# A change to a kernel

A Trainium2 kernel in raw Bass. Each change is traced through the code before it is run; then its result is given, and at the end why.

## The inputs

From the reference program:

~~~python
kernel_name = 'mk_early_fusion_d2_tok_img256_r4_885d6a'
~~~

The reference program's inputs, by name, type and shape:

~~~text
x: float32 [32, 3, 224, 224]
txt: float32 [32, 77, 64]
L0_tok_W: float32 [64, 768]
L0_tok_b: float32 [64]
L0_attn_Lambda_re: float32 [64]
L0_attn_Lambda_im: float32 [64]
L0_attn_P_re: float32 [64]
L0_attn_P_im: float32 [64]
L0_attn_Q_re: float32 [64]
L0_attn_Q_im: float32 [64]
L0_attn_B_re: float32 [64]
L0_attn_B_im: float32 [64]
L0_attn_C_re: float32 [64, 64]
L0_attn_C_im: float32 [64, 64]
L0_attn_step: float32 [1]
L0_attn_D: float32 [1]
L0_attn_W_fc: float32 [64, 64]
L0_attn_b_fc: float32 [64]
L0_attn_ln_g: float32 [64]
L0_attn_ln_b: float32 [64]
L0_ffn_router_w: float32 [8, 64]
L0_ffn_w1: float32 [8, 682, 64]
L0_ffn_w2: float32 [8, 64, 682]
L0_ffn_w3: float32 [8, 682, 64]
L1_attn_w_itr_att: float32 [192]
L1_attn_w1: float32 [128, 64]
L1_attn_w2: float32 [128, 64]
L1_attn_w3: float32 [128, 64]
L1_attn_b1: float32 [64]
L1_attn_b2: float32 [64]
L1_attn_b3: float32 [64]
L1_ffn_Wq_pk: float32 [64, 512]
L1_ffn_pk_keys: float32 [2, 64, 8, 32]
L1_ffn_Wq: float32 [64, 512]
L1_ffn_keys_table: float32 [32768, 64]
L1_ffn_values_table: float32 [32768, 64]
L1_ffn_Wo: float32 [512, 64]
~~~

## The kernel

This version passes the check below. Parts that the changes do not touch are left out, as marked.

~~~python
from contextlib import ExitStack
import concourse.bass as bass
from concourse import mybir
from concourse.alu_op_type import AluOpType as ALU
F32 = mybir.dt.float32
F32R = mybir.dt.float32r
ACT = mybir.ActivationFunctionType
AX = mybir.AxisListType
NB = 32
C = 64
NIMG = 196
TOK = 273
NTXT = TOK - NIMG
CP = 91
# ... lines 15 to 21 stand in the diff
        self.nc, self.stage, self.ctx, self.sems = nc, stage, ExitStack(), []
    def __enter__(self):
        return self
    def __exit__(self, *a):
        done = self.ctx.__exit__(*a)
        self.nc.clear_and_free_semaphores(self.sems)
        self.nc.all_engine_barrier()
        return done
    def sb(self, name, shape, dt=F32):
        return self.ctx.enter_context(self.nc.sbuf_tensor(f"{self.stage}_{name}", shape, dt))
    def ps(self, name, shape, dt=F32):
        return self.ctx.enter_context(self.nc.psum_tensor(f"{self.stage}_{name}", shape, dt))
    def sem(self, name):
        self.sems.append(self.nc.alloc_semaphore(name=f"{self.stage}_{name}"))
        return self.sems[-1]
    def pool_dma_sem(self, name):
        return self.program.enter_context(self.nc.semaphore(f"{self.stage}_{name}"))
    def block(self):
        return self.ctx.enter_context(self.nc.Block())
class Chain:
    def __init__(self, eng, sem, i=0, per=0):
        self.eng, self.sem, self.i, self.per, self.n = eng, sem, i, per, 0
    def step(self, ins):
        self.n += 1
        ins.then_inc(self.sem, 1)
    def sync(self):
        self.eng.wait_ge(self.sem, self.i * self.per + self.n)
    def link(self, ins):
        self.step(ins)
        self.sync()
    def close(self):
        assert self.n == self.per, (self.n, self.per)
class Norm:
    STEPS = 11
    def __init__(self, nc, m, held, name="norm"):
        self.nc, self.held = nc, held
        self.stats = m.sb(f"{name}_stats", [CP, 2, CH, 6])
        self.mv = m.sb(f"{name}_mv", [CP, 2, CH, 2])
# ... lines 60 to 65 stand in the diff
        ch.sync()
        ch.eng.sem_inc(self.held, 1)
        for c in range(CH):
            ch.step(nc.vector.bn_aggr(mv[:, c, :], stats[:, c, :]))
# ... lines 70 to 75 stand in the diff
            ch.step(nc.vector.tensor_scalar(out[:, c, :], x[:, c, :], mv[:, c, 0:1], mv[:, c, 1:2],
                                            ALU.subtract, ALU.mult))
        ch.sync()
    def scalar(self, act, j, s):
        act.wait_ge(self.var_ready, s + 1)
        sd = self.mv[:, j, :, 1]
        self.nc.scalar.activation(sd, sd, ACT.Sqrt).then_inc(self.root_ready, 1)
def stage_tokens(nc, d):
    with Mem(nc, "tok") as m:
# ... lines 85 to 88 left out
        ident = m.sb("ident", [128, 128])
        h = m.sb("h", [CP, 2, CH, C])
        xn = m.sb("xn", [CP, 2, CH, C])
        xT = m.sb("xT", [C, 2, TOK])
        ps_h = [m.ps(f"ps_h{j}", [C, 512]) for j in range(2)]
        ps_t = [m.ps(f"ps_t{j}", [CP, CH, C]) for j in range(2)]
        ps_x = [m.ps(f"ps_x{j}", [C, 512]) for j in range(2)]
        held = m.sem("held")
        weights_in = m.sem("weights_in")
# ... lines 98 to 102 left out
        h_ready = m.sem("h_ready")
        normed = m.sem("normed")
        x_turned = m.sem("x_turned")
        xT_ready = m.sem("xT_ready")
        stored = [m.pool_dma_sem(f"stored{j}") for j in range(2)]
        out_free = m.sem("out_free")
        dve = m.sem("dve")
        norm = Norm(nc, m, held)
        block = m.block()
        @block.sync
        def _(sp):
            sp.dma_start(w[:], d["tokW"]).then_inc(weights_in, 16)
            sp.dma_start(b[:], d["tokb"]).then_inc(weights_in, 16)
            sp.dma_start(ident[:], d["ident"]).then_inc(weights_in, 16)
            with sp.Fori(0, NB // 2) as i:
                for j in range(2):
                    s = i * 2 + j
                    sp.wait_ge(h_turned, s + 1)
                    sp.dma_start(xp[:, j], d["patches"][s]).then_inc(pixels_in[j], 16)
                    sp.dma_start(hT[:, j, NIMG:TOK], d["txtT"][s]).then_inc(text_in[j], 16)
# ... lines 123 to 153 left out
        def _(act):
# ... lines 155 to 158 left out
            with act.Fori(0, NB // 2) as i:
                for j in range(2):
                    act.wait_ge(embedded, i * 2 + j + 1)
                    act.wait_ge(h_turned, i * 2 + j + 1)
                    nc.scalar.activation(hT[:, j, 0:NIMG], ps_h[j][:, 0:NIMG], ACT.Identity,
                                         bias=b[:, 0:1]).then_inc(hT_ready, 1)
# ... lines 165 to 174 left out
        def _(v):
            with v.Fori(0, NB // 2) as i:
                ch = Chain(v, dve, i, 2 * Norm.STEPS)
                for j in range(2):
                    v.wait_ge(h_ready, i * 2 + j + 3)
                    v.wait_ge(out_free, i * 2 + j + 1)
                    v.wait_ge(x_turned, i * 2 + j + 1)
                    norm.vector(ch, h[:, j], xn[:, j], j, i * 2 + j)
                    v.sem_inc(normed, 1)
                ch.close()
# ... lines 185 to 201 left out
def stage_ssm_kernel(nc, d):
    with Mem(nc, "ssm") as m:
# ... lines 204 to 213 left out
        R = m.sb("R", [128, 2, 2, C + 1])
# ... lines 215 to 219 left out
        ps = [m.ps(f"ps{c}", [CP, 512]) for c in range(CH)]
        psk = m.ps("psk", [C, 512])
        loaded, sums, turned, done, stored, dve = (m.sem(n) for n in
# ... lines 223 to 225 left out
        block = m.block()
        @block.sync
        def _(sp):
            for t, n in ((par, "par"), (cq, "cq"), (tanr, "tanr"), (tanc, "tanc"), (dft, "dft")):
                sp.dma_start(t[:], d[n]).then_inc(loaded, 16)
            sp.wait_ge(done, 1)
            sp.dma_start(d["krev"], kr[:]).then_inc(stored, 16)
            sp.wait_ge(stored, 16)
        @block.vector
        def _(v):
            ch = Chain(v, dve)
            tt, ts, stt = nc.vector.tensor_tensor, nc.vector.tensor_scalar, nc.vector.scalar_tensor_tensor
# ... lines 238 to 318 left out
def stage_conv(nc, d):
    with Mem(nc, "conv") as m:
        G = 8
# ... lines 322 to 325 left out
        ps = [m.ps(f"ps{j}", [NB, 512]) for j in range(8)]
        x_in = m.sem("x_in")
        toep_in = [m.sem(f"toep_in{g}") for g in range(NG)]
        summed, taken, stored = m.sem("summed"), m.sem("taken"), [m.pool_dma_sem(f"stored{j}") for j in range(2)]
        block = m.block()
        krev = d["krev"]
        @block.sync
        def _(sp):
            sp.dma_start(x[:], d["xn"].rearrange("b p c e -> p b c e")).then_inc(x_in, 16)
            for g in range(NG):
                src = krev[g * G:(g + 1) * G, 0:TOK]
                src = bass.AP(tensor=src.tensor, offset=src.offset,
                              ap=[[1, CP], [TOK + CP, G], [1, TOK]])
                sp.dma_start(toep[:, g * G:(g + 1) * G, :], src).then_inc(toep_in[g], 16)
# ... lines 340 to 352 left out
        def _(act):
            for h in range(C):
                g, k = h // G, h % G
                act.wait_ge(summed, h + 1)
                if k == 0 and g >= 2:
                    act.wait_ge(stored[g % 2], g // 2 * 16)
                nc.scalar.activation(y[:, g % 2, k, :], ps[h % 8][:, 0:TOK][:, ::-1], ACT.Copy).then_inc(taken, 1)
        @block.gpsimd
        def _(g_):
            for g in range(NG):
                g_.wait_ge(taken, (g + 1) * G)
                g_.dma_start(d["conv"][:, g * G:(g + 1) * G, :], y[:, g % 2]).then_inc(stored[g % 2], 16)
            for j in range(2):
                g_.wait_ge(stored[j], NG // 2 * 16)
class Tail:
    def __init__(self, nc, m, d, held, ident, names):
        self.nc, self.d, self.held, self.ident, self.names = nc, d, held, ident, names
        self.h = m.sb("new_h", [CP, 2, CH, C])
        self.x = m.sb("new_x", [CP, 2, CH, C])
        self.xT = m.sb("new_xT", [C, 2, TOK])
        self.ps = m.ps("ps_new_xT", [C, 512])
        self.h_ready = m.sem("new_h_ready")
        self.normed = m.sem("normed")
        self.x_turned = m.sem("x_turned")
        self.xT_ready = m.sem("xT_ready")
        self.stored = [m.pool_dma_sem(f"stored{j}") for j in range(2)]
        self.out_free = m.sem("out_free")
        self.norm = Norm(nc, m, held)
    def vector_begin(self, v, s):
        v.wait_ge(self.out_free, s + 1)
        v.wait_ge(self.x_turned, s + 1)
    def vector(self, ch, j, s):
        ch.eng.sem_inc(self.h_ready, 1)
        self.norm.vector(ch, self.h[:, j], self.x[:, j], j, s)
        ch.eng.sem_inc(self.normed, 1)
    def tensor_start(self, pe):
        pe.sem_inc(self.x_turned, 2)
    def tensor(self, pe, j, s):
        pe.wait_ge(self.normed, s + 1)
        pe.wait_ge(self.xT_ready, s + 1)
        pe.sem_inc(self.held, 1)
        for c in range(CH):
            last = self.nc.tensor.transpose(self.ps[:, c * CP:(c + 1) * CP], self.x[:, j, c, :],
                                            self.ident[0:CP, 0:CP])
        last.then_inc(self.x_turned, 1)
    def scalar_start(self, act):
        act.sem_inc(self.xT_ready, 1)
    def scalar(self, act, j, s):
# ... lines 401 to 424 stand in the diff
        w = m.sb("w", [C, C])
        D = m.sb("D", [C, 1])
        rows = m.sb("rows", [CP, 3, CH, C])
        hin = m.sb("hin", [CP, 2, CH, C])
        xin = m.sb("xin", [CP, 2, CH, C])
        xT = m.sb("xT", [C, 2, TOK])
# ... lines 431 to 436 left out
        ps = [m.ps(f"ps_fc{j}", [CP, CH, C]) for j in range(2)]
        held = m.sem("held")
        weights_in = m.sem("weights_in")
        loaded = [m.sem(f"loaded{j}") for j in range(2)]
        taken = m.sem("taken")
# ... lines 442 to 444 left out
        tail = Tail(nc, m, d, held, ident, ("h1", None, "x1T"))
        inner = Norm(nc, m, held, "inner")
        block = m.block()
        @block.sync
        def _(sp):
            for a, n in ((ident, "ident"), (w, "fcT"), (D, "skipD"), (rows, "mix_rows")):
                sp.dma_start(a[:], d[n]).then_inc(weights_in, 16)
            with sp.Fori(0, NB // 2) as i:
                for j in range(2):
                    s = i * 2 + j
                    sp.wait_ge(taken, s + 1)
                    sp.dma_start(hin[:, j], d["h0"][s]).then_inc(loaded[j], 16)
                    sp.dma_start(xin[:, j], d["xn"][s]).then_inc(loaded[j], 16)
                    sp.dma_start(xT[:, j], d["xnT"][s]).then_inc(loaded[j], 16)
                    sp.dma_start(cv[:, j], d["conv"][s]).then_inc(loaded[j], 16)
        @block.vector
        def _(v):
            v.sem_inc(taken, 2)
            v.wait_ge(weights_in, 64)
            with v.Fori(0, NB // 2) as i:
# ... lines 465 to 476 left out
                for j in range(2):
# ... lines 478 to 484 left out
                    v.sem_inc(taken, 1)
# ... lines 486 to 505 left out
        def _(pe):
            tail.tensor_start(pe)
            pe.wait_ge(weights_in, 64)
            with pe.Fori(0, NB // 2) as i:
                for j in range(2):
                    pe.wait_ge(y1_ready, i * 2 + j + 3)
                    pe.sem_inc(held, 1)
                    for c in range(CH):
                        last = nc.tensor.matmul(ps[j][:, c, :], y1[:, j, c * CP:(c + 1) * CP], w[:],
                                                start=True, stop=True)
                    last.then_inc(fc_done, 1)
                for j in range(2):
                    tail.tensor(pe, j, i * 2 + j)
        @block.gpsimd
        def _(g):
            tail.gpsimd(g)
E = 8
# ... lines 523 to 734 stand in the diff
        ident = m.sb("ident", [128, 128])
        mix = m.sb("mix", [K1, K1])
        wtop = m.sb("wtop", [K1, 3 * C])
        wbot = m.sb("wbot", [C, 3 * C])
        xT = m.sb("xT", [K1, 2, TOK])
        x = m.sb("x", [CP, 2, CH, C])
        hin = m.sb("hin", [CP, 2, CH, C])
# ... lines 742 to 744 left out
        ex = m.sb("ex", [CP, 2, CH, TOK])
# ... lines 746 to 753 left out
        held = m.sem("held")
        weights_in = m.sem("weights_in")
        loaded = [m.sem(f"loaded{j}") for j in range(2)]
# ... lines 757 to 761 left out
        tail = Tail(nc, m, d, held, ident, ("h3", None, "x3T"))
        block = m.block()
        @block.sync
        def _(sp):
            for a, n in ((ident, "ident"), (mix, "pair_mix"), (wtop, "pair_top"), (wbot, "pair_bot")):
                sp.dma_start(a[:], d[n]).then_inc(weights_in, 16)
            with sp.Fori(0, NB // 2) as i:
                for j in range(2):
                    s = i * 2 + j
                    sp.wait_ge(taken, s + 1)
                    sp.dma_start(xT[0:C, j], d["x2T"][s]).then_inc(loaded[j], 16)
                    sp.dma_start(x[:, j], d["x2"][s]).then_inc(loaded[j], 16)
                    sp.dma_start(hin[:, j], d["h2"][s]).then_inc(loaded[j], 16)
# ... lines 775 to 813 left out
        def _(act):
# ... lines 815 to 817 left out
            with act.Fori(0, NB // 2) as i:
                for j in range(2):
# ... lines 820 to 823 left out
                    for c in range(CH):
                        last = nc.scalar.activation(ex[:, j, c, :], psA[c][:, 0:TOK], ACT.Exp,
                                                    bias=mx[:, j, c:c + 1], accum_out=sm[:, j, c:c + 1])
# ... lines 827 to 842 left out
        def _(v):
            tt, ts = nc.vector.tensor_tensor, nc.vector.tensor_scalar
# ... lines 845 to 877 left out
        def _(g):
            tail.gpsimd(g)
HEADS = 8
NK = 64
# ... lines 882 to 890 left out
def stage_keys(nc, d):
    with Mem(nc, "keys") as m:
        wq = m.sb("wq", [DK, 2, HEADS, C])
        keys = m.sb("keys", [DK, 2, HEADS, NK])
        both = m.sb("both", [C, HEADS, 2, NK])
        proj = m.sb("proj", [128, HEADS, 128])
        raw = m.sb("raw", [128, 2, NT4, 128])
        new = m.sb("new", [128, 2, NT4, 128])
        ps = [m.ps(f"ps{k}", [C, 4, 2, NK]) for k in range(2)]
        pst = [m.ps(f"pst{k}", [128, 4, 128]) for k in range(4)]
        loaded, done, copied, stored, scaled = (m.sem(n) for n in ("loaded", "done", "copied", "stored", "scaled"))
        raw_in = [m.sem(f"raw_in{j}") for j in range(2)]
        new_out = [m.sem(f"new_out{j}") for j in range(2)]
        projected = m.sem("projected")
        taken = [m.sem(f"taken{k}") for k in range(2)]
        stored_table = [m.pool_dma_sem(f"stored_table{j}") for j in range(2)]
        block = m.block()
# ... lines 908 to 941 left out
        def take(eng, which, copy):
            for h in range(HEADS):
                if h >= 2:
                    eng.wait_ge(new_out[h % 2], h // 2 * 16)
                for g in range(which, QUADS, 2):
                    at = h * QUADS + g
                    eng.wait_ge(projected, at + 1)
                    copy(new[:, h % 2, 4 * g:4 * g + 4], pst[at % 4][:]).then_inc(taken[which], 1)
        @block.scalar
        def _(act):
            for k in range(2):
                act.wait_ge(done, k + 1)
                nc.scalar.activation(both[:, 4 * k:4 * k + 4], ps[k][:], ACT.Copy).then_inc(copied, 1)
            take(act, 0, lambda out, in_: nc.scalar.activation(out, in_, ACT.Copy))
        @block.vector
        def _(v):
            v.wait_ge(loaded, 48)
            nc.vector.tensor_scalar(proj[0:C], proj[0:C], C ** -0.5, None, ALU.mult).then_inc(scaled, 1)
            take(v, 1, nc.vector.tensor_copy)
        @block.gpsimd
        def _(g_):
            for h in range(HEADS):
                for k in range(2):
                    g_.wait_ge(taken[k], (h + 1) * QUADS // 2)
                g_.dma_start(d["table"][h], new[:, h % 2]).then_inc(stored_table[h % 2], 16)
                g_.wait_ge(stored_table[h % 2], h // 2 * 16 + 16)
                g_.sem_inc(new_out[h % 2], 16)
def stage_memory(nc, d):
    with Mem(nc, "mem") as m:
        ident = m.sb("ident", [128, 128])
        tri = m.sb("tri", [CP, CH, TOK])
        acc = m.sb("acc", [CP, NB, CH, C])
        pick_in = m.sb("pick_in", [128, NT4 // 4, 128])
        pick = m.sb("pick", [128, NT4, 128], F32R)
# ... lines 976 to 980 left out
        S = m.sb("S", [CP, CH, 2 * NK])
# ... lines 982 to 992 left out
        RING = 4
        ex = m.sb("ex", [128, RING, TOK])
# ... lines 995 to 1007 left out
        held = m.sem("held")
        consts_in = m.sem("consts_in")
# ... lines 1010 to 1019 left out
        z_done, ex_ready, wt_ready, kv_done = (m.sem(n) for n in ("z_done", "ex_ready", "wt_ready", "kv_done"))
# ... lines 1021 to 1025 left out
        stored = m.sem("stored")
        dve_a, dve_c = m.sem("dve_a"), m.sem("dve_c")
        block = m.block()
# ... lines 1029 to 1252 left out
        def _(v):
# ... lines 1254 to 1268 left out
            chains = {}
            wide = lambda a, n: a.unsqueeze(2).broadcast_to((CP, CH, n))
# ... lines 1271 to 1409 left out
        def _(g):
            tt = nc.gpsimd.tensor_tensor
            def a_sums(u):
# ... lines 1413 to 1421 left out
                tt(cand[:, :, at + 6:at + 14], lists[:, :, 0, 8:16],
                   lists[:, :, 1, 0:1].broadcast_to((CP, CH, 8)), ALU.add).then_inc(sums_ready, 1)
            def a_shift(u):
                g.wait_ge(cut_ready, u + 1)
                tt(S[:, :, 0:NK], S[:, :, 0:NK], cut[:].unsqueeze(2).broadcast_to((CP, CH, NK)), ALU.subtract)\
                    .then_inc(cut_done, 1)
            with g.Fori(0, HEADS * NB) as u:
                a_sums(u)
                a_shift(u)
# ... lines 1431 to 1437 stand in the diff
}
def program(nc, d):
# ... lines 1440 to 1446 stand in the diff
    con = np.concatenate
    n = {k: np.asarray(v) for k, v in a.items()}
    p = n["x"].reshape(NB, 3, 14, 16, 14, 16).transpose(0, 1, 3, 5, 2, 4).reshape(NB, KT, 128, NIMG)
    two = lambda v: con([v, v])
    re_im = lambda k: con([n[k + "_re"], n[k + "_im"]])
    im_re = lambda k: con([n[k + "_im"], n[k + "_re"]])
    sign = con([np.ones(C), -np.ones(C)]).astype(np.float32)
# ... lines 1454 to 1462 left out
    out = {
# ... lines 1464 to 1471 left out
        "tanc": tan.astype(np.float32).reshape(CH, CP).T,
        "dft": dft.astype(np.float32),
    }
    row = lambda v: np.broadcast_to(v, (CP, CH, C))
    out["fcT"] = n[A + "W_fc"].T
    out["skipD"] = np.broadcast_to(n[A + "D"], (C, 1))
    out["mix_rows"] = np.stack([row(n[A + k]) for k in ("b_fc", "ln_g", "ln_b")], 1)
    F = "L0_ffn_"
# ... lines 1480 to 1488 stand in the diff
    mix[:C, C] = wi[:C]
    mix[C, :C] = wi[C:2 * C]
    mix[np.arange(C), np.arange(C)] = wi[2 * C:]
    out["pair_mix"] = mix
    w = con([n[P + k] for k in ("w1", "w2", "w3")], 1)
    bias = con([n[P + k] for k in ("b1", "b2", "b3")])
    out["pair_top"] = con([w[:C], bias[None]])
# ... lines 1496 to 1523 left out
~~~

## The check

Each version is built for the chip and then run in the instruction-level simulator with its race detector on. The run must end, and the outputs must be finite and agree with the reference within bounds. A version can fail by a data race, a semaphore race, a deadlock, NaN or inf, wrong values, a read of memory that it has not written, or a refusal by the build. The simulator fills memory that was never written with NaN and refuses most reads of bytes that still belong to an earlier tile.

## Change 1, to the kernel above

~~~diff
--- before.py
+++ after.py
@@ -15,7 +15,7 @@
 CH = 3
 KT = 6
 LN_EPS = 1e-5
-STAGE = 8
+STAGE = 9
 class Mem:
     program = None
     def __init__(self, nc, stage):
@@ -60,6 +60,9 @@
         self.var_ready = m.sem(f"{name}_var_ready")
         self.root_ready = m.sem(f"{name}_root_ready")
     def vector(self, ch, x, out, j, s):
+        self.vector_var(ch, x, j)
+        self.vector_scale(ch, x, out, j, s)
+    def vector_var(self, ch, x, j):
         nc, stats, mv = self.nc, self.stats[:, j], self.mv[:, j]
         for c in range(CH):
             ch.step(nc.vector.bn_stats(stats[:, c, :], x[:, c, :]))
@@ -70,6 +73,8 @@
         ch.sync()
         ch.link(nc.vector.tensor_scalar(mv[:, :, 1], mv[:, :, 1], LN_EPS, None, ALU.add))
         ch.eng.sem_inc(self.var_ready, 1)
+    def vector_scale(self, ch, x, out, j, s):
+        nc, mv = self.nc, self.mv[:, j]
         ch.eng.wait_ge(self.root_ready, s + 1)
         ch.link(nc.vector.reciprocal(mv[:, :, 1], mv[:, :, 1]))
         for c in range(CH):
@@ -401,24 +406,27 @@
         act.wait_ge(self.x_turned, s + 3)
         act.wait_ge(self.out_free, s + 1)
         self.nc.scalar.activation(self.xT[:, j], self.ps[:, 0:TOK], ACT.Copy).then_inc(self.xT_ready, 1)
+    def store(self, g, j, s):
+        hn, xn, xTn = self.names
+        g.wait_ge(self.normed, s + 1)
+        g.sem_inc(self.held, 1)
+        g.dma_start(self.d[hn][s], self.h[:, j]).then_inc(self.stored[j], 16)
+        if xn:
+            g.dma_start(self.d[xn][s], self.x[:, j]).then_inc(self.stored[j], 16)
+        g.wait_ge(self.xT_ready, s + 2)
+        g.sem_inc(self.held, 1)
+        g.dma_start(self.d[xTn][s], self.xT[:, j]).then_inc(self.stored[j], 16)
+    def free(self, g, j, i):
+        kinds = 3 if self.names[1] else 2
+        g.wait_ge(self.stored[j], i * (16 * kinds) + 16 * kinds)
+        g.sem_inc(self.out_free, 1)
     def gpsimd(self, g):
-        hn, xn, xTn = self.names
         g.sem_inc(self.out_free, 2)
-        kinds = 3 if xn else 2
         with g.Fori(0, NB // 2) as i:
             for j in range(2):
-                s = i * 2 + j
-                g.wait_ge(self.normed, s + 1)
-                g.sem_inc(self.held, 1)
-                g.dma_start(self.d[hn][s], self.h[:, j]).then_inc(self.stored[j], 16)
-                if xn:
-                    g.dma_start(self.d[xn][s], self.x[:, j]).then_inc(self.stored[j], 16)
-                g.wait_ge(self.xT_ready, s + 2)
-                g.sem_inc(self.held, 1)
-                g.dma_start(self.d[xTn][s], self.xT[:, j]).then_inc(self.stored[j], 16)
+                self.store(g, j, i * 2 + j)
             for j in range(2):
-                g.wait_ge(self.stored[j], i * (16 * kinds) + 16 * kinds)
-                g.sem_inc(self.out_free, 1)
+                self.free(g, j, i)
 def stage_mix(nc, d):
     with Mem(nc, "mix") as m:
         ident = m.sb("ident", [128, 128])
@@ -523,212 +531,347 @@
 HID = 682
 HT = 114
 NT = 6
+GB = 8
+def stage_gates(nc, d):
+    with Mem(nc, "gates") as m:
+        G3 = GB * CH
+        ident = m.sb("ident", [128, 128])
+        router = m.sb("router", [C, E])
+        x = m.sb("x", [C, 2, GB, TOK])
+        top = m.sb("top", [CP, G3, 8])
+        logit = m.sb("logit", [CP, G3, E])
+        ex = m.sb("ex", [CP, G3, E])
+        mask = m.sb("mask", [CP, G3, E])
+        gate = m.sb("gate", [CP, 2, G3, E])
+        s1 = m.sb("s1", [CP, G3])
+        gT = m.sb("gT", [E, 2, GB, TOK])
+        ps_l = [m.ps(f"ps_l{j}", [CP, 512]) for j in range(2)]
+        ps_t = [m.ps(f"ps_t{k}", [E, 512]) for k in range(4)]
+        held = m.sem("held")
+        consts_in = m.sem("consts_in")
+        loaded = [m.sem(f"loaded{j}") for j in range(2)]
+        routed, lifted, ex_ready, gate_ready, turned, copied, blocks_turned, dve = (m.sem(n) for n in (
+            "routed", "lifted", "ex_ready", "gate_ready", "turned", "copied", "blocks_turned", "dve"))
+        stored = [m.pool_dma_sem(f"stored{j}") for j in range(2)]
+        out_free = m.sem("out_free")
+        block = m.block()
+        @block.sync
+        def _(sp):
+            sp.dma_start(ident[:], d["ident"]).then_inc(consts_in, 16)
+            sp.dma_start(router[:], d["routerT"]).then_inc(consts_in, 16)
+            with sp.Fori(0, NB // GB // 2) as i:
+                for j in range(2):
+                    sp.wait_ge(routed, i * 2 + (j + 1))
+                    for k in range(GB):
+                        sp.dma_start(x[:, j, k], d["x1T"][i * (2 * GB) + (j * GB + k)]).then_inc(loaded[j], 16)
+        @block.tensor
+        def _(pe):
+            pe.sem_inc(routed, 2)
+            pe.wait_ge(consts_in, 32)
+            def route(b, i, j):
+                pe.wait_ge(loaded[j], i * (16 * GB) + 16 * GB)
+                pe.wait_ge(lifted, b + 1)
+                pe.sem_inc(held, 1)
+                for k in range(GB):
+                    for c in range(CH):
+                        n = k * CH + c
+                        last = nc.tensor.matmul(ps_l[j][:, n * E:(n + 1) * E], x[:, j, k, c * CP:(c + 1) * CP],
+                                                router[:], start=True, stop=True)
+                last.then_inc(routed, 1)
+            with pe.Fori(0, NB // GB // 2) as i:
+                for j in range(2):
+                    route(i * 2 + j, i, j)
+                for j in range(2):
+                    b = i * 2 + j
+                    pe.wait_ge(gate_ready, b + 1)
+                    for k in range(GB):
+                        pe.wait_ge(copied, b * GB + (k + 1))
+                        pe.sem_inc(held, 1)
+                        for c in range(CH):
+                            last = nc.tensor.transpose(ps_t[k % 4][:, c * CP:(c + 1) * CP],
+                                                       gate[:, j, k * CH + c, :], ident[0:CP, 0:CP])
+                        last.then_inc(turned, 1)
+        @block.scalar
+        def _(act):
+            act.sem_inc(copied, 4)
+            act.sem_inc(blocks_turned, 2)
+            with act.Fori(0, NB // GB // 2) as i:
+                for j in range(2):
+                    act.wait_ge(lifted, i * 2 + (j + 3))
+                    nc.scalar.activation(ex[:], logit[:], ACT.Exp).then_inc(ex_ready, 1)
+                for j in range(2):
+                    act.wait_ge(out_free, i * 2 + (j + 1))
+                    for k in range(GB):
+                        act.wait_ge(turned, i * (2 * GB) + (j * GB + k + 1))
+                        nc.scalar.activation(gT[:, j, k], ps_t[k % 4][:, 0:TOK], ACT.Copy).then_inc(copied, 1)
+                    act.sem_inc(blocks_turned, 1)
+        @block.vector
+        def _(v):
+            tt, ts = nc.vector.tensor_tensor, nc.vector.tensor_scalar
+            v.sem_inc(lifted, 2)
+            wide = lambda a: a.unsqueeze(2).broadcast_to((CP, G3, E))
+            with v.Fori(0, NB // GB // 2) as i:
+                ch = Chain(v, dve, i, 2 * (1 + G3 + 10))
+                for j in range(2):
+                    v.wait_ge(routed, i * 2 + (j + 3))
+                    ch.link(nc.vector.tensor_copy(logit[:].rearrange("p c e -> p (c e)"), ps_l[j][:, 0:G3 * E]))
+                    v.sem_inc(held, 1)
+                    for n in range(G3):
+                        ch.step(nc.vector.max(top[:, n, :], logit[:, n, :]))
+                    ch.sync()
+                    ch.link(tt(mask[:], logit[:], wide(top[:, :, 1]), ALU.is_ge))
+                    ch.link(tt(logit[:], logit[:], wide(top[:, :, 0]), ALU.subtract))
+                    v.sem_inc(lifted, 1)
+                    v.wait_ge(ex_ready, i * 2 + (j + 1))
+                    v.wait_ge(blocks_turned, i * 2 + (j + 1))
+                    ch.link(nc.vector.tensor_reduce(s1[:], ex[:], AX.X, ALU.add))
+                    ch.link(nc.vector.reciprocal(s1[:], s1[:]))
+                    ch.link(tt(ex[:], ex[:], wide(s1[:]), ALU.mult))
+                    ch.link(tt(ex[:], ex[:], mask[:], ALU.mult))
+                    ch.link(nc.vector.tensor_reduce(s1[:], ex[:], AX.X, ALU.add))
+                    ch.link(ts(s1[:], s1[:], 1e-9, None, ALU.add))
+                    ch.link(nc.vector.reciprocal(s1[:], s1[:]))
+                    ch.link(tt(gate[:, j], ex[:], wide(s1[:]), ALU.mult))
+                    v.sem_inc(gate_ready, 1)
+                ch.close()
+        @block.gpsimd
+        def _(g):
+            g.sem_inc(out_free, 2)
+            with g.Fori(0, NB // GB // 2) as i:
+                for j in range(2):
+                    for k in range(GB):
+                        g.wait_ge(copied, i * (2 * GB) + (j * GB + k + 5))
+                        g.sem_inc(held, 1)
+                        g.dma_start(d["gates"][i * (2 * GB) + (j * GB + k)].rearrange("q h t -> (q h) t"), gT[:, j, k]).then_inc(stored[j], 16)
+                for j in range(2):
+                    g.wait_ge(stored[j], i * (16 * GB) + 16 * GB)
+                    g.sem_inc(out_free, 1)
 def stage_experts(nc, d):
     with Mem(nc, "moe") as m:
+        TILES = E * NT
+        Q = E // 2
+        HALF = TILES // 2
         ident = m.sb("ident", [128, 128])
-        router = m.sb("router", [C, E])
-        pick = m.sb("pick", [E, E // 2, 128])
-        w13 = m.sb("w13", [128, E, NT * HT])
+        raw = m.sb("raw", [128, 2, NT * HT])
+        high = [m.sb(f"high{k}", [128, E, NT * HT], F32R) for k in (1, 3)]
+        low = [m.sb(f"low{k}", [128, E, NT * HT], F32R) for k in (1, 3)]
         w2 = m.sb("w2", [HT, E, NT, C])
         x = m.sb("x", [128, 2, TOK])
+        X = m.sb("X", [128, 2, TOK + 1], F32R)
         hin = m.sb("hin", [CP, 2, CH, C])
-        top = m.sb("top", [CP, CH, 8])
-        neg = m.sb("neg", [CP, CH])
-        logit = m.sb("logit", [CP, CH, E])
-        ex = m.sb("ex", [CP, CH, E])
-        gate = m.sb("gate", [CP, CH, E])
-        mask = m.sb("mask", [CP, CH, E])
-        s1 = m.sb("s1", [CP, CH])
-        gT = m.sb("gT", [E, TOK])
-        G = m.sb("G", [128, 2, TOK])
+        G = m.sb("G", [128, 2, Q, TOK])
         sg = m.sb("sg", [HT, 2, TOK])
-        hh = m.sb("hh", [HT, 2, TOK])
-        ty = m.sb("ty", [128, 2, TOK])
+        hh = m.sb("hh", [HT, 4, TOK])
+        ty = m.sb("ty", [128, TOK])
         acc = m.sb("acc", [128, 2, TOK])
         ps1 = [m.ps(f"ps1{k}", [HT, 512]) for k in range(2)]
         ps3 = [m.ps(f"ps3{k}", [HT, 512]) for k in range(2)]
-        psy = m.ps("psy", [128, 512])
+        psy = [m.ps(f"psy{k}", [128, 512]) for k in range(2)]
         psg = m.ps("psg", [128, 512])
-        psr = m.ps("psr", [128, 512])
         held = m.sem("held")
         weights_in = m.sem("weights_in")
-        loaded = [m.sem(f"loaded{j}") for j in range(2)]
-        taken = m.sem("taken")
-        names = ("routed", "logit_ready", "top_ready", "ex_ready", "gate_ready", "gate_turned", "gT_ready",
-                 "spread", "G_ready", "G_used", "up_done", "sg_ready", "hh_ready", "down_done", "y_taken",
-                 "acc_ready", "acc_turned", "acc_taken")
-        (routed, logit_ready, top_ready, ex_ready, gate_ready, gate_turned, gT_ready, spread, G_ready,
-         G_used, up_done, sg_ready, hh_ready, down_done, y_taken, acc_ready, acc_turned,
-         acc_taken) = (m.sem(n) for n in names)
-        dve = m.sem("dve")
+        raw_in = [m.sem(f"raw_in{k}") for k in range(2)]
+        x_in = [m.sem(f"x_in{j}") for j in range(2)]
+        rest_in = [m.sem(f"rest_in{j}") for j in range(2)]
+        names = ("high_ready", "split", "x_high", "X_ready", "up1_done", "up3_done", "sg_ready", "hh_ready",
+                 "down_done", "y_taken", "acc_ready", "acc_turned", "acc_taken")
+        (high_ready, split, x_high, X_ready, up1_done, up3_done, sg_ready, hh_ready, down_done, y_taken,
+         acc_ready, acc_turned, acc_taken) = (m.sem(n) for n in names)
+        dve_y, dve_t = m.sem("dve_y"), m.sem("dve_t")
         tail = Tail(nc, m, d, held, ident, ("h2", "x2", "x2T"))
         block = m.block()
-        TILES = E * NT
-        Q = E // 2
         def place(n):
             q, r = divmod(n, 2 * NT)
             return 2 * q + r % 2, r // 2
+        def samples(eng, sample, end):
+            sample(0, 0, 0, False)
+            sample(0, 1, 1, True)
+            with eng.Fori(1, NB // 2) as i:
+                for j in range(2):
+                    sample(i, j, i * 2 + j, True)
+            end(NB - 1, 1)
         @block.sync
         def _(sp):
-            for a, n in ((ident, "ident"), (router, "routerT"), (pick, "pick"), (w13, "w13"), (w2, "w2")):
-                sp.dma_start(a[:], d[n]).then_inc(weights_in, 16)
+            sp.dma_start(ident[:], d["ident"]).then_inc(weights_in, 16)
+            sp.dma_start(w2[:], d["w2"]).then_inc(weights_in, 16)
+            for e in range(E):
+                for k in range(2):
+                    if e:
+                        sp.wait_ge(split, 2 * e - 1 + k)
+                    for half in range(2):
+                        sp.dma_start(raw[half * C:half * C + C, k], d[("w1T", "w3T")[k]][:, e]).then_inc(raw_in[k], 16)
             with sp.Fori(0, NB // 2) as i:
                 for j in range(2):
                     s = i * 2 + j
-                    sp.wait_ge(taken, s + 1)
+                    sp.wait_ge(X_ready, s + 1)
                     for half in range(2):
-                        sp.dma_start(x[half * C:half * C + C, j], d["x1T"][s]).then_inc(loaded[j], 16)
-                    sp.dma_start(hin[:, j], d["h1"][s]).then_inc(loaded[j], 16)
+                        sp.dma_start(x[half * C:half * C + C, j], d["x1T"][s]).then_inc(x_in[j], 16)
+                    sp.wait_ge(acc_taken, s + 1)
+                    sp.dma_start(hin[:, j], d["h1"][s]).then_inc(rest_in[j], 16)
+                    for half in range(2):
+                        sp.dma_start(G[half * C:half * C + C, j],
+                                     d["gates"][s][:, half].unsqueeze(0).broadcast_to((C, Q, TOK)))\
+                            .then_inc(rest_in[j], 16)
         @block.tensor
         def _(pe):
             tail.tensor_start(pe)
-            pe.wait_ge(weights_in, 80)
-            with pe.Fori(0, NB // 2) as i:
-                for j in range(2):
-                    s = i * 2 + j
-                    base = s * TILES
-                    def up(n):
-                        e, t = place(n)
-                        pe.wait_ge(hh_ready, base + n + 1)
-                        cols = slice(t * HT, (t + 1) * HT)
-                        nc.tensor.matmul(ps1[n % 2][:, 0:TOK], w13[0:C, e, cols], x[0:C, j], start=True, stop=True)
-                        nc.tensor.matmul(ps3[n % 2][:, 0:TOK], w13[C:128, e, cols], x[C:128, j],
-                                         start=True, stop=True).then_inc(up_done, 1)
-                    pe.wait_ge(loaded[j], i * 48 + 48)
-                    pe.wait_ge(gT_ready, s + 1)
-                    pe.sem_inc(held, 1)
-                    for c in range(CH):
-                        last = nc.tensor.matmul(psr[0:CP, c * E:(c + 1) * E], x[0:C, j, c * CP:(c + 1) * CP],
-                                                router[:], start=True, stop=True)
-                    last.then_inc(routed, 1)
-                    up(0)
-                    for n in range(TILES):
-                        if n + 1 < TILES:
-                            up(n + 1)
-                        e, t = place(n)
-                        if n == NT:
-                            pe.wait_ge(gate_ready, s + 1)
-                            pe.sem_inc(held, 1)
-                            for c in range(CH):
-                                last = nc.tensor.transpose(psr[0:E, c * CP:(c + 1) * CP], gate[:, c, :],
-                                                           ident[0:CP, 0:CP])
-                            last.then_inc(gate_turned, 1)
-                        if n % (2 * NT) == 2 * NT - 2:
-                            pe.wait_ge(gT_ready, s + 2)
-                            pe.wait_ge(G_ready, s * Q + n // (2 * NT) + 1)
-                            pe.wait_ge(acc_taken, s + 1)
-                            nc.tensor.matmul(psg[:, 0:TOK], pick[:, n // (2 * NT), :], gT[:],
-                                             start=True, stop=True).then_inc(spread, 1)
-                        if n % (2 * NT) == 0:
-                            pe.wait_ge(y_taken, s * Q + n // (2 * NT) + 1)
-                        pe.wait_ge(hh_ready, base + n + 3)
-                        p = (e % 2) * C
-                        nc.tensor.matmul(psy[p:p + C, 0:TOK], w2[:, e, t, :], hh[:, n % 2],
-                                         start=t == 0, stop=t == NT - 1).then_inc(down_done, 1)
-                    pe.wait_ge(acc_ready, s + 1)
-                    pe.sem_inc(held, 1)
-                    for c in range(CH):
-                        last = nc.tensor.transpose(psg[0:CP, c * 128:(c + 1) * 128],
-                                                   acc[:, j, c * CP:(c + 1) * CP], ident[:, :])
-                    last.then_inc(acc_turned, 1)
-                for j in range(2):
-                    tail.tensor(pe, j, i * 2 + j)
+            pe.wait_ge(weights_in, 32)
+            pe.wait_ge(split, 2 * E)
+            def up(s, j, n):
+                e, t = place(n)
+                cols = slice(t * HT, (t + 1) * HT)
+                for k, ps, free, off in ((0, ps1, sg_ready, 1), (1, ps3, hh_ready, 3)):
+                    pe.wait_ge(free, s * TILES + (n + off))
+                    nc.tensor.matmul(ps[n % 2][:, 0:TOK + 1], high[k][:, e, cols], X[:, j], start=True, stop=False)
+                    nc.tensor.matmul(ps[n % 2][:, 0:TOK + 1], low[k][:, e, cols], X[:, j], start=False, stop=True)\
+                        .then_inc((up1_done, up3_done)[k], 1)
+            def down(s, n):
+                q = n // (2 * NT)
+                if n % (2 * NT) == 0:
+                    pe.wait_ge(y_taken, s * Q + (q + 1))
+                pe.wait_ge(hh_ready, s * TILES + (n + 6))
+                for p in range(2):
+                    e, t = place(n + p)
+                    last = nc.tensor.matmul(psy[q % 2][p * C:p * C + C, 0:TOK], w2[:, e, t, :], hh[:, (n + p) % 4],
+                                            start=t == 0, stop=t == NT - 1)
+                last.then_inc(down_done, 1)
+            def turn_sums(s, j):
+                pe.wait_ge(acc_ready, s + 1)
+                pe.wait_ge(acc_taken, s + 2)
+                pe.sem_inc(held, 1)
+                for c in range(CH):
+                    last = nc.tensor.transpose(psg[0:CP, c * 128:(c + 1) * 128],
+                                               acc[:, j, c * CP:(c + 1) * CP], ident[:, :])
+                last.then_inc(acc_turned, 1)
+            def sample(i, j, s, behind):
+                pe.wait_ge(X_ready, s + 3)
+                for n in range(0, TILES, 2):
+                    up(s, j, n)
+                    up(s, j, n + 1)
+                    if n:
+                        down(s, n - 2)
+                    elif behind:
+                        down(s - 1, TILES - 2)
+                    if behind and n == 4:
+                        turn_sums(s - 1, 1 - j)
+                    if behind and n == 24:
+                        tail.tensor(pe, 1 - j, s - 1)
+            def end(s, j):
+                down(s, TILES - 2)
+                turn_sums(s, j)
+                tail.tensor(pe, j, s)
+            samples(pe, sample, end)
         @block.scalar
         def _(act):
-            act.sem_inc(gT_ready, 1)
-            act.sem_inc(G_ready, 1)
             tail.scalar_start(act)
-            with act.Fori(0, NB // 2) as i:
-                for j in range(2):
-                    s = i * 2 + j
-                    base = s * TILES
-                    def tiles(a, b):
-                        for n in range(a, b):
-                            act.wait_ge(up_done, base + n + 1)
-                            act.wait_ge(hh_ready, base + n + 1)
-                            nc.scalar.activation(sg[:, n % 2], ps1[n % 2][:, 0:TOK], ACT.Silu)\
-                                .then_inc(sg_ready, 1)
-                    act.wait_ge(top_ready, s + 1)
-                    for c in range(CH):
-                        last = nc.scalar.activation(ex[:, c, :], logit[:, c, :], ACT.Exp,
-                                                    bias=neg[:, c:c + 1])
-                    last.then_inc(ex_ready, 1)
-                    tiles(0, NT + 1)
-                    act.wait_ge(gate_turned, s + 1)
-                    act.wait_ge(G_ready, s * Q + 1)
-                    nc.scalar.activation(gT[:], psr[0:E, 0:TOK], ACT.Copy).then_inc(gT_ready, 1)
-                    for q in range(Q):
-                        tiles(max(NT + 1, q * 2 * NT), (q + 1) * 2 * NT)
-                        act.wait_ge(spread, s * Q + q + 1)
-                        act.wait_ge(G_used, s * Q + q + 1)
-                        nc.scalar.activation(G[:, q % 2], psg[:, 0:TOK], ACT.Copy).then_inc(G_ready, 1)
-                    tail.norm.scalar(act, j, s)
-                for j in range(2):
-                    tail.scalar(act, j, i * 2 + j)
+            for e in range(E):
+                for k in range(2):
+                    act.wait_ge(raw_in[k], e * 32 + 32)
+                    nc.scalar.activation(high[k][:, e], raw[:, k], ACT.Copy).then_inc(high_ready, 1)
+            act.sem_inc(sg_ready, 2)
+            def sample(i, j, s, behind):
+                for n in range(TILES):
+                    act.wait_ge(up1_done, s * TILES + (n + 1))
+                    act.wait_ge(hh_ready, s * TILES + (n + 3))
+                    nc.scalar.activation(sg[:, n % 2], ps1[n % 2][:, 0:TOK], ACT.Silu).then_inc(sg_ready, 1)
+                    if behind and n == 14:
+                        tail.norm.scalar(act, 1 - j, s - 1)
+                    if behind and n == 27:
+                        tail.scalar(act, 1 - j, s - 1)
+            def end(s, j):
+                tail.norm.scalar(act, j, s)
+                tail.scalar(act, j, s)
+            samples(act, sample, end)
         @block.vector
         def _(v):
-            tt, ts = nc.vector.tensor_tensor, nc.vector.tensor_scalar
-            v.sem_inc(taken, 2)
-            v.sem_inc(hh_ready, 2)
-            v.sem_inc(y_taken, 1)
-            v.sem_inc(G_used, 2)
-            v.sem_inc(acc_taken, 1)
-            v.wait_ge(weights_in, 80)
-            with v.Fori(0, NB // 2) as i:
-                ch = Chain(v, dve, i, 2 * (1 + 3 + 1 + 9 + 7 + 2 + Norm.STEPS))
-                for j in range(2):
-                    s = i * 2 + j
-                    base = s * TILES
-                    def tiles(a, b):
-                        for n in range(a, b):
-                            v.wait_ge(sg_ready, base + n + 1)
-                            if n >= 2:
-                                v.wait_ge(down_done, base + n - 1)
-                            tt(hh[:, n % 2], sg[:, n % 2], ps3[n % 2][:, 0:TOK], ALU.mult).then_inc(hh_ready, 1)
-                    wide = lambda a: a.unsqueeze(2).broadcast_to((CP, CH, E))
-                    v.wait_ge(routed, s + 1)
-                    ch.link(nc.vector.tensor_copy(logit[:].rearrange("p c e -> p (c e)"), psr[0:CP, 0:CH * E]))
-                    v.sem_inc(held, 1)
-                    for c in range(CH):
-                        ch.step(nc.vector.max(top[:, c, :], logit[:, c, :]))
-                    ch.sync()
-                    ch.link(ts(neg[:], top[:, :, 0], -1.0, None, ALU.mult))
-                    v.sem_inc(top_ready, 1)
-                    v.wait_ge(ex_ready, s + 1)
-                    ch.link(nc.vector.tensor_reduce(s1[:], ex[:], AX.X, ALU.add))
-                    ch.link(nc.vector.reciprocal(s1[:], s1[:]))
-                    ch.step(tt(gate[:], ex[:], wide(s1[:]), ALU.mult))
-                    ch.link(tt(mask[:], logit[:], wide(top[:, :, 1]), ALU.is_ge))
-                    ch.link(tt(gate[:], gate[:], mask[:], ALU.mult))
-                    ch.link(nc.vector.tensor_reduce(s1[:], gate[:], AX.X, ALU.add))
-                    ch.link(ts(s1[:], s1[:], 1e-9, None, ALU.add))
-                    ch.link(nc.vector.reciprocal(s1[:], s1[:]))
-                    ch.link(tt(gate[:], gate[:], wide(s1[:]), ALU.mult))
-                    v.sem_inc(gate_ready, 1)
-                    for q in range(Q):
-                        tiles(q * 2 * NT, (q + 1) * 2 * NT)
-                        v.wait_ge(down_done, base + (q + 1) * 2 * NT)
-                        v.wait_ge(G_ready, s * Q + q + 2)
-                        if q == 0:
-                            ch.link(tt(acc[:, j], psy[:, 0:TOK], G[:, q % 2], ALU.mult))
-                        else:
-                            ch.link(tt(ty[:, 0], psy[:, 0:TOK], G[:, q % 2], ALU.mult))
-                            ch.link(tt(acc[:, j], acc[:, j], ty[:, 0], ALU.add))
-                        v.sem_inc(y_taken, 1)
-                        v.sem_inc(G_used, 1)
+            tt = nc.vector.tensor_tensor
+            for e in range(E):
+                for k in range(2):
+                    v.wait_ge(high_ready, 2 * e + k + 1)
+                    tt(low[k][:, e], raw[:, k], high[k][:, e].bitcast(F32), ALU.subtract).then_inc(split, 1)
+            v.sem_inc(hh_ready, 4)
+            v.sem_inc(y_taken, 2)
+            v.sem_inc(down_done, 2)
+            v.sem_inc(acc_taken, 2)
+            chains = {}
+            def take(s, j, q):
+                v.wait_ge(down_done, s * HALF + ((q + 1) * NT + 2))
+                if q == 0:
+                    chains["y"] = Chain(v, dve_y, s, 2 * Q - 1)
+                ch = chains["y"]
+                gate = G[:, j, q]
+                if q == 0:
+                    ch.link(tt(acc[:, j], psy[q % 2][:, 0:TOK], gate, ALU.mult))
+                else:
+                    ch.link(tt(ty[:], psy[q % 2][:, 0:TOK], gate, ALU.mult))
+                v.sem_inc(y_taken, 1)
+                if q:
+                    ch.link(tt(acc[:, j], acc[:, j], ty[:], ALU.add))
+                if q == Q - 1:
                     v.sem_inc(acc_ready, 1)
-                    v.wait_ge(acc_turned, s + 1)
-                    tail.vector_begin(v, s)
-                    both = psg[0:CP, 0:CH * 128].rearrange("p (c h e) -> p c h e", c=CH, h=2)
-                    ch.link(tt(tail.h[:, j], both[:, :, 0, :], hin[:, j], ALU.add))
-                    ch.link(tt(tail.h[:, j], both[:, :, 1, :], tail.h[:, j], ALU.add))
-                    v.sem_inc(acc_taken, 1)
-                    v.sem_inc(taken, 1)
-                    tail.vector(ch, j, s)
-                ch.close()
+                    ch.close()
+            def add(s, j):
+                chains["t"] = ch = Chain(v, dve_t, s, 2 + Norm.STEPS)
+                v.wait_ge(acc_turned, s + 1)
+                tail.vector_begin(v, s)
+                both = psg[0:CP, 0:CH * 128].rearrange("p (c h e) -> p c h e", c=CH, h=2)
+                ch.link(tt(tail.h[:, j], both[:, :, 0, :], hin[:, j], ALU.add))
+                ch.link(tt(tail.h[:, j], both[:, :, 1, :], tail.h[:, j], ALU.add))
+                v.sem_inc(acc_taken, 1)
+                v.sem_inc(tail.h_ready, 1)
+            def scale(s, j):
+                tail.norm.vector_scale(chains["t"], tail.h[:, j], tail.x[:, j], j, s)
+                v.sem_inc(tail.normed, 1)
+                chains["t"].close()
+            def sample(i, j, s, behind):
+                v.wait_ge(rest_in[j], i * 48 + 48)
+                for n in range(TILES):
+                    v.wait_ge(up3_done, s * TILES + (n + 1))
+                    v.wait_ge(sg_ready, s * TILES + (n + 3))
+                    if n % 2 == 0:
+                        v.wait_ge(down_done, s * HALF + (n // 2 + 1))
+                    tt(hh[:, n % 4], sg[:, n % 2], ps3[n % 2][:, 0:TOK], ALU.mult).then_inc(hh_ready, 1)
+                    if behind and n == 2:
+                        take(s - 1, 1 - j, Q - 1)
+                    if behind and n == 8:
+                        add(s - 1, 1 - j)
+                    if behind and n == 10:
+                        tail.norm.vector_var(chains["t"], tail.h[:, 1 - j], 1 - j)
+                    if behind and n == 20:
+                        scale(s - 1, 1 - j)
+                    if n in (14, 26, 38):
+                        take(s, j, (n - 14) // 12)
+            def end(s, j):
+                take(s, j, Q - 1)
+                add(s, j)
+                tail.norm.vector_var(chains["t"], tail.h[:, j], j)
+                scale(s, j)
+            samples(v, sample, end)
         @block.gpsimd
         def _(g):
-            tail.gpsimd(g)
+            nc.gpsimd.memset(X[:].bitcast(F32), 0.0).then_inc(x_high, 1)
+            g.sem_inc(tail.out_free, 2)
+            g.sem_inc(X_ready, 2)
+            g.wait_ge(x_high, 1)
+            def sample(i, j, s, behind):
+                first = type(i) is int
+                g.wait_ge(x_in[j], i * 32 + 32)
+                if not first:
+                    g.wait_ge(up3_done, (s - 1) * TILES)
+                g.sem_inc(held, 1)
+                nc.gpsimd.tensor_copy(X[:, j, 0:TOK], x[:, j]).then_inc(x_high, 1)
+                g.wait_ge(x_high, s + 2)
+                nc.gpsimd.tensor_tensor(X[C:128, j, 0:TOK], x[C:128, j], X[C:128, j, 0:TOK].bitcast(F32),
+                                        ALU.subtract).then_inc(X_ready, 1)
+                g.wait_ge(X_ready, s + 3)
+                if not first:
+                    tail.store(g, j, s - 2)
+                    tail.free(g, j, i - 1)
+            def end(s, j):
+                for j in range(2):
+                    tail.store(g, j, NB - 2 + j)
+                    tail.free(g, j, NB // 2 - 1)
+            samples(g, sample, end)
 def stage_pairs(nc, d):
     with Mem(nc, "pair") as m:
         K1 = C + 1
@@ -1431,7 +1574,7 @@
 SCRATCH = {
     "h0": (NB, CP, CH, C), "xn": (NB, CP, CH, C), "xnT": (NB, C, TOK),
     "krev": (C, TOK + CP), "conv": (NB, C, TOK),
-    "h1": (NB, CP, CH, C), "x1T": (NB, C, TOK),
+    "h1": (NB, CP, CH, C), "x1T": (NB, C, TOK), "gates": (NB, E // 2, 2, TOK),
     "h2": (NB, CP, CH, C), "x2": (NB, CP, CH, C), "x2T": (NB, C, TOK),
     "h3": (NB, CP, CH, C), "x3T": (NB, C, TOK), "score_w": (HEADS, C, 2 * NK),
     "table": (HEADS, 128, NT4, 128),
@@ -1440,7 +1583,7 @@
     for name, shape in SCRATCH.items():
         d[name] = nc.dram_tensor(name, shape, F32, kind="Internal").ap()
     with ExitStack() as Mem.program:
-        for stage in (stage_tokens, stage_ssm_kernel, stage_conv, stage_mix, stage_experts, stage_pairs,
+        for stage in (stage_tokens, stage_ssm_kernel, stage_conv, stage_mix, stage_gates, stage_experts, stage_pairs,
                       stage_keys, stage_memory)[:STAGE]:
             stage(nc, d)
 def lay_out(np, a):
@@ -1480,9 +1623,8 @@
     pad = ((0, 0), (0, NT * HT - HID), (0, 0))
     w1, w3 = (np.pad(n[F + k], pad).transpose(2, 0, 1) for k in ("w1", "w3"))
     out["routerT"] = n[F + "router_w"].T
-    out["w13"] = con([w1, w3])
+    out["w1T"], out["w3T"] = w1, w3
     out["w2"] = np.pad(n[F + "w2"].transpose(0, 2, 1), pad).reshape(E, NT, HT, C).transpose(2, 0, 1, 3)
-    out["pick"] = (np.arange(E)[:, None, None] == 2 * np.arange(E // 2)[:, None] + np.arange(128) // C).astype(np.float32)
     P = "L1_attn_"
     wi = n[P + "w_itr_att"]
     mix = np.zeros((C + 1, C + 1), np.float32)
~~~

### Trace

1. Hunks in order.
 - `STAGE` goes from 8 to 9, since one stage is added.
 - `Norm.vector` is split into `vector_var` and `vector_scale`.
 - `Tail.gpsimd` is split into `store` and `free`.
 - New `stage_gates`: `ps_l` ×2 and `ps_t` ×4 banks, `x`, `gate` and `gT` double, semaphores `routed`, `lifted`, `copied`, `blocks_turned`.
 - `stage_experts` is rewritten: F32R `high`/`low`/`X`, `psy` ×2, `hh` ×4, work of sample s-1 folded into sample s, samples 0 and 1 peeled, a `chains` dict for `dve_y` and `dve_t`.
 - `SCRATCH` gains `gates`; the stage list gains `stage_gates`; inputs become `w1T` and `w3T`, and `pick` goes.

2. Space in `moe`. Per partition, the weights are raw 5472, high 43776, low 43776 and w2 12288 bytes; the rest is about 30 KB, so the total is near 136 KB of about 208 KB. PSUM: 2+2+2+1 plus the tail's 1 is 8 banks. Both fit.

3. Split halves of `Norm` and `Tail`. Steps: 3 bn_stats, 3 aggr, 1 add, then 1 reciprocal and 3 tensor_scalar, which is 11 = `STEPS`. `free` waits `i * 48 + 48` for three kinds, as before. Other callers reach the same order.

4. `stage_gates`, batches 0 to 3. `routed` starts at 2, so the x slot of batch 2 waits for 3, which means batch 0 is routed. `lifted` starts at 2, and `route` waits `b + 1`, so `ps_l` of b-2 has been copied out. Tile T waits `copied` T+1, with 4 given at the start, so T-4 has been copied. The store waits T+5, which is T's own copy. Is single `ex` overwritten while batch 0 still reads it? ScalarE's exp for batch 1 waits `lifted` 4, which VectorE raises only after all linked steps of batch 0. `gate[:, j]` of batch 2 waits `blocks_turned` 3, raised after ScalarE has seen every transpose of batch 0. Steps: 1+24+2+8 = 35 per batch, equal to `1 + G3 + 10`. No fault.

5. Weight preparation. DMA of expert e, half k waits `split` at `2 * e - 1 + k`, which is the subtraction for e-1, k. `high_ready` `2e+k+1` orders raw and high before the subtraction. PE waits `split` 16. Every slot of `high` and `low` is written by then. `X` is zeroed whole by the memset, so column 273 is initialised.

6. X and the Pool queue. Sample 2 waits `up3_done` 48, so sample 0's matmuls have read X slot 0. The copy's completion is awaited by `x_high` `s + 2` (memset 1, copies s+1) before the in-place subtraction. At s=2, `store(0)` waits `normed` 1 and `xT_ready` 2, both produced during sample 1, whose X is already prepared. No cycle appears. The end stores 30 and 31, and the last loop trip stops at 29.

7. Tile counters. With N = 48s+n: `sg_ready` N+1 frees ps1 of N-2; `hh_ready` N+3 frees ps3; `hh_ready` N+6 means hh N+1 is written; `down_done` N/2+1 means the pair at N-4 has been used. `y_taken` `4s+q+1` frees psy of two groups before. The two halves of psy lie in different quadrants, and the Trainium skill's PSUM page clears has_written bits per bank and quadrant, so the interleaved groups stand.

8. Placement in the stream. `down(s-1, 46)` runs at PE n=0, `take` q=3 at VectorE n=2, `turn_sums` at PE n=4, `add` at n=8, variance at 10, root at ScalarE n=14, scale at 20, turn at PE 24, copy at ScalarE 27. Each producer precedes its consumer, so no deadlock here.

9. `dve_t`. `add` makes `chains["t"]` with its own s, and `vector_var` and `scale` use it inside the same call of `sample`. Steps 2+11 = 13. This closes.

10. `dve_y`. The chain is made only here: `if q == 0: chains["y"] = Chain(v, dve_y, s, 2 * Q - 1)`. q=0 to 2 run in sample s, while q=3 runs in the next call as `take(s - 1, 1 - j, Q - 1)`. Does the dict hold the right chain at each call? Python traces the loop body once.
 - Sample 1 (peeled) closes sample 0's chain with i=0: right.
 - Loop body j=0 is traced after peeled sample 1, so the dict holds the chain with the constant i=1. Its `sync` is `wait_ge(self.sem, self.i * self.per + self.n)`, that is constant 1*7+6 = 13, then 14.
 - Loop body j=1 holds the chain of `i * 2`, which fits s-1.
 `close()` sees n = 7 = per in each case, so the build's assertion is silent.

11. Running that constant. Trip i=1: the previous sample is 1, five steps give 7+5 = 12, and waits 13 and 14 are right. Trip i=2: the previous sample is 3, so `dve_y` already stands at 3*7+5 = 26. The multiply into `ty` would make it 27, but the wait asks for 13 and passes at once. Middle trip i=8: the count is 15*7+5 = 110, with the same waits of 13 and 14.

12. What the empty waits release at i=2, j=0. `tt(ty[:], psy[q % 2]...)` is followed by `v.sem_inc(y_taken, 1)` and `tt(acc[:, j], acc[:, j], ty[:], ALU.add)`, which reads `ty` with nothing awaiting its write. The Trainium skill's VectorE page states that the drain does not make a same-engine read after write safe. Then `v.sem_inc(acc_ready, 1)` is a sequencer increment; the PSUM page says such an increment can fire while the engine instruction is still in flight. By itself `acc_ready` does not keep PE's `turn_sums` from reading `acc` while the addition writes it, but `up(s, j, 5)` before it waits for `hh_ready` `s * 48 + 8`, the product of tile 3, which VectorE issues after the addition. Could another wait cover the `ty` pair? Between the two tensor_tensor calls stand only the stale wait and the increment, so none does. The pair is unordered on every schedule.

13. The tail of the loop. `end(31, 1)` takes q=3 with the chain left by body j=1, whose i is the loop's register, used after the loop. What that register then holds is not shown. A value of 16 would ask for 33*7+6 = 237 of at most 224 and would hang, but this lies at sample 31, behind the race at trip 2. A refusal by the builder is possible and not shown.

14. Weighing. Gates, slots, counters and space hold. The certain fault is the constant chain in loop body j=0: from the second loop trip the `dve_y` waits are already met, leaving `ty` unordered. The stale register in `end` is met later. The forecast is a data race on SBUF, first on `ty` between the two VectorE instructions.

Verdict before the run: it fails with a data race (chance of passing: 4 in 100).

### Result

The version failed with a data race.

~~~text
RaceCondition: Single-core race (core 0)
READ(moe_ty) without proper synchronization with prior op WRITE(moe_ty) which is DVE instruction #1729, but this READ is only synchronized with DVE instructions through #1726.
Prior Instruction I-5417 : DVE TensorTensor wait:S[moe_down_done]>=R[DVE_tmp_5414] out=[dt.float32@moe_ty_set:[[273, 128], [1, 273]]] in=[dt.float32@moe_psy1_set:[[512, 128], [1, 273]], dt.float32@moe_G_set+1911:[[2184, 128], [1, 273]]] op=AluOpType.mult  update:S[moe_dve_y]++1
Current Instruction I-5420 : DVE TensorTensor out=[dt.float32@moe_acc_set+273:[[546, 128], [1, 273]]] in=[dt.float32@moe_acc_set+273:[[546, 128], [1, 273]], dt.float32@moe_ty_set:[[273, 128], [1, 273]]] op=AluOpType.add  update:S[moe_dve_y]++1
~~~

## Why change 1 failed

Another version passed the same check. Against the failing version:

~~~diff
--- before.py
+++ after.py
@@ -39,8 +39,8 @@
     def block(self):
         return self.ctx.enter_context(self.nc.Block())
 class Chain:
-    def __init__(self, eng, sem, i=0, per=0):
-        self.eng, self.sem, self.i, self.per, self.n = eng, sem, i, per, 0
+    def __init__(self, eng, sem, i=0, per=0, done=0):
+        self.eng, self.sem, self.i, self.per, self.n = eng, sem, i, per, done
     def step(self, ins):
         self.n += 1
         ins.then_inc(self.sem, 1)
@@ -796,9 +796,7 @@
             chains = {}
             def take(s, j, q):
                 v.wait_ge(down_done, s * HALF + ((q + 1) * NT + 2))
-                if q == 0:
-                    chains["y"] = Chain(v, dve_y, s, 2 * Q - 1)
-                ch = chains["y"]
+                ch = Chain(v, dve_y, s, 2 * Q - 1, done=max(2 * q - 1, 0))
                 gate = G[:, j, q]
                 if q == 0:
                     ch.link(tt(acc[:, j], psy[q % 2][:, 0:TOK], gate, ALU.mult))
~~~

The rule comes from the code. `Chain.sync` waits for `self.i * self.per + self.n`, but `chains["y"]` is built only at `q == 0` and used again at q=3 in the next call of `sample`. Python traces the loop body once, so body j=0 keeps the chain of peeled sample 1: its waits are the constants 13 and 14.

The message fits this call. The G offset 1911 is 7*273, so j=1 and q=3; acc+273 is j=1; the bank is `moe_psy1`. In the first trip the count before is 12 and 13 is right. In the trip i=2 it is already 26, so the wait passes and I-5420 reads `ty` with I-5417 (#1729) unordered; the message does not print the trip.

In the repair, `Chain(v, dve_y, s, 2 * Q - 1, done=max(2 * q - 1, 0))` takes the current s and starts at 0, 1, 3 or 5 steps; the `done` parameter carries that. It makes every wait name the true count, which cures the fault.

A chip could be harmed too: the Trainium skill's VectorE page measured stale reads between consecutive same-engine instructions without a semaphore wait, and only a wait that is already met and an increment stand between these two, though the cases measured there were a `[P,1]` scalar operand and the tail of a tile, not a full-width read like this one. The `acc_ready` increment that follows is early too, but before `turn_sums` PE has waited for the `hh_ready` of tile 3, which VectorE issues after the addition.

The trace in hindsight. Steps 10 and 11 decided it: one traced body, constant waits 13 and 14 against a count of 26 at i=2, then the `ty` pair in step 12, which the message names. Recounted: 7+6 = 13, 3*7+5 = 26, 15*7+5 = 110, 33*7+6 = 237 of 224. Nothing in the `ty` steps of it fails. Step 13 rests on the loop register after the loop, which is not printed; the result does not settle it. The passing version lacks that doubt, since `take` there uses the s of `end(NB - 1, 1)`.

To carry over. When work is carried from one traced loop body into the next through a Python dict, check which iteration's index the stored object holds, especially one made in a peeled iteration, and recompute its waits for the second trip.
